# A change to a kernel

A Trainium2 kernel in raw Bass. Each change is traced through the code before it is run; then its result is given, and at the end why.

## The kernel

This version passes the check below. Parts that the changes do not touch are left out, as marked.

~~~python
from contextlib import ExitStack
import numpy as np
import concourse.bass as bass
from concourse import mybir
F32 = mybir.dt.float32
BF16 = mybir.dt.bfloat16
U32 = mybir.dt.uint32
ALU = mybir.AluOpType
ACT = mybir.ActivationFunctionType
AXX = mybir.AxisListType.X
P = 128
BATCH, SEQ = 8, 256
TOKENS = BATCH * SEQ
CHUNK = 512
NCHUNK = TOKENS // CHUNK
PER = CHUNK // SEQ
BANK = 512
BANKS = 8
MASKED = -3.0e38
DEPTH, L0_HEADS, L0_DIM, WINDOW = 2, 8, 64, 64
INNER = L0_HEADS * L0_DIM
# ... lines 22 to 24 left out
HEADS, KD = 16, P // 16
# ... lines 26 to 28 left out
    at, out = 0, {}
# ... lines 30 to 39 left out
COL = {n: i for i, n in enumerate(COLUMNS)}
# ... lines 41 to 50 stand in the diff
W, W_N = {}, {}
for _l in range(DEPTH):
    W[f"L0f{_l}"], W_N[f"L0f{_l}"] = packed([("qkv", 3 * INNER), ("wo", INNER),
# ... lines 54 to 64 left out
        self.sem, self.base = sem, base
# ... lines 66 to 69 left out
        self.eng, self.sem, self.n = eng, sem, 0
    def did(self, inst):
        inst.then_inc(self.sem, 1)
        self.n += 1
    def wait_ge(self):
        self.eng.wait_ge(self.sem, self.n)
class Arena:
    def __init__(self, whole, columns):
        self.whole, self.columns, self.used = whole, columns, 0
    def take(self, columns, rows=P):
        at = self.used
# ... lines 81 to 83 left out
    def take_bf16(self, columns, rows=P):
# ... lines 85 to 91 left out
class Kern:
    def __init__(self, nc, ctx, ins, out):
        self.nc, self.ctx, self.ins, self.out = nc, ctx, ins, out
        self.X = self.sbuf("residual", [P, TOKENS])
# ... lines 96 to 102 stand in the diff
        self.masks_b = self.sbuf("masks_b", [P, MASKS_N], BF16)
        self.minus = self.sbuf("minus", [PARTS * HEADS, SEQ], BF16)
        self.probs = self.sbuf("probs", [P, 16 * BATCH])
        self.arena_n = 28032 + 10 * P + P
        self.whole = self.sbuf("arena", [P, self.arena_n])
        self.ps = ctx.enter_context(nc.psum_tensor("ps", [P, BANKS, BANK], F32))
# ... lines 109 to 120 stand in the diff
        return self.ctx.enter_context(self.nc.sbuf_tensor(name, shape, dtype))
# ... lines 122 to 132 left out
    def K(self, name):
        at, n = CONST[name]
        return self.const[:, at:at + n]
    def C(self, name):
        return self.cols[:, COL[name]:COL[name] + 1]
    def wp(self, group, name):
        at, n = W[group][name]
        return self.wt[group][:, at:at + n]
    def mm(self, o, lhsT, rhs, start=True, stop=True):
        return self.nc.tensor.matmul(o, lhsT, rhs, start=start, stop=stop, skip_group_check=True)
# ... lines 143 to 147 left out
    def sig(self, name, per):
        return self.k.flag(name, per)
    def wait_ge(self, eng, flag, n):
        if n > 0:
            eng.wait_ge(flag.sem, flag.at(n))
# ... lines 153 to 169 left out
        self.src, self.dst, self.eps, self.sq, self.sd, self.scale, self.shift = src, dst, eps, sq, sd, scale, shift
# ... lines 171 to 173 left out
    def sig(self, name, per):
        return self.k.flag(f"{self.tag}_{name}", per)
# ... lines 176 to 186 left out
        k, S, sd = self.k, self.k.nc.scalar, self.sd[:, chunk(c)]
# ... lines 188 to 190 left out
        S.activation(sd, sd, ACT.Exp, scale=-0.5).then_inc(self.inverted.sem, 1)
    def finish(self, eng, ch, c):
        k, x, V, d = self.k, self.k.ps[:, self.centers[c], :], self.k.nc.vector, self.dst[:, chunk(c)]
# ... lines 194 to 201 left out
    def tensor(self, eng, src_ready=None):
# ... lines 203 to 216 left out
    def vector(self, eng, ch, each=None):
# ... lines 218 to 229 left out
class L0Norm(Stage):
# ... lines 231 to 249 left out
    def vector(self, eng, ch):
# ... lines 251 to 255 left out
        self.attend.shift_high(eng, 0)
# ... lines 257 to 263 stand in the diff
        a = self.arena
# ... lines 265 to 273 left out
        self.prob = [a.take(4 * SEQ).rearrange("p (j t s) -> p j t s", j=4, t=2) for _ in range(2)]
        self.probT = [a.take(2 * SEQ).rearrange("p (j t s) -> p j t s", j=2, t=2) for _ in range(4)]
        self.oT = [a.take(4 * SEQ).rearrange("p (j s) -> p j s", j=4) for _ in range(2)]
        self.spare = self.prob[1].rearrange("p j t s -> p (j t s)").rearrange("p (t s) -> p t s", t=2)
        self.rn = [a.take(64).rearrange("p (x m) -> p x m", x=4) for _ in range(2)]
        self.mx, self.negm, self.total, self.rinv = ([a.take(8) for _ in range(2)] for _ in range(4))
        C, N, G = NCHUNK, self.BLOCKS * NCHUNK, self.GROUPS
        self.low_shifted, self.high_shifted = self.sig("low_shifted", C), self.sig("high_shifted", C)
        self.projected, self.squared, self.rotated, self.placed = (self.sig(n, N) for n in ("projected", "squared", "rotated", "placed"))
        self.norm_summed, self.norm_copied, self.columned = (self.sig(n, C) for n in ("norm_summed", "norm_copied", "columned"))
        self.rooted, self.rn_ready, self.mixed = (self.sig(n, k_) for n, k_ in (("rooted", C), ("rn_ready", C), ("mixed", 32 * BATCH)))
# ... lines 285 to 310 stand in the diff
        return self.prod[(n + 1) % 3], 2 * ((n - 3) // 2 + 1)
    def read(self, eng, n):
        self.wait_ge(eng, self.squared, min(n, self.BLOCKS * NCHUNK))
        self.wait_ge(eng, self.rotated, min(n, self.BLOCKS * NCHUNK))
# ... lines 315 to 318 left out
    def project(self, eng, G, second):
# ... lines 320 to 325 left out
        if n < self.BLOCKS:
# ... lines 327 to 339 stand in the diff
        k = self.k
        self.wait_ge(eng, self.squared, self.BLOCKS * (c + 1))
        self.wait_ge(eng, self.normed, 4 * c)
        for half in range(2):
            for m in range(4):
# ... lines 345 to 384 stand in the diff
        b, g = G // 2, G % 2
        self.wait_ge(eng, self.turn_copied, 2 * G + 2)
        self.wait_ge(eng, self.mixed, 32 * (b + 1))
        va = self.va[b % 3]
        for p in range(2):
            pt = self.probT[(2 * G + p) % 4]
            for x, (t, s0, n) in enumerate(((0, 0, P), (1, 0, WINDOW), (1, WINDOW, WINDOW))):
                for j in range(2):
                    h, at = 4 * g + 2 * p + j, p * SEQ + t * P + s0
                    o = mm(k.ps[L0_DIM * j:L0_DIM * (j + 1), 6, at:at + n], va[:, x, h * L0_DIM:(h + 1) * L0_DIM], pt[:, j, t, s0:s0 + n])
# ... lines 395 to 403 stand in the diff
        if self.r < DEPTH:
            eng.wait_ge(k.loaded[self.w], 16)
        for G in self.steps():
# ... lines 407 to 423 stand in the diff
                self.value(eng, self.value_at(G))
# ... lines 425 to 427 left out
                    o = k.nc.tensor.transpose(ps[:, 7, x * P:(x + 1) * P], self.sums[:, x * P:(x + 1) * P], k.K("ident"))
# ... lines 429 to 439 left out
            if G == self.GROUPS:
# ... lines 441 to 448 stand in the diff
                self.glu.norm.mean(eng, 2)
    def center(self, eng, c):
        self.wait_ge(eng, self.exped, 2 * self.GROUPS)
        self.read(eng, self.BLOCKS * NCHUNK)
        self.wait_ge(eng, self.v_copied, self.TILES * NCHUNK)
        self.glu.wait_shifted(eng, c)
        self.glu.norm.center(c)
    def shift_next(self, eng, c):
        self.wait_ge(eng, self.valued, self.TILES * NCHUNK)
        self.wait_ge(eng, self.rotated, self.BLOCKS * NCHUNK)
        self.wait_ge(eng, self.added, PER * (c + 1))
    def spread_norms(self, eng, c, b):
        k = self.k
        self.wait_ge(eng, self.widened, PER * c + b + 1)
        self.wait_ge(eng, self.clamped, c + 1)
        self.wait_ge(eng, self.normed, 2 * (PER * c + b))
        for g in range(2):
            for t in range(2):
                at, wide = g * SEQ + t * P, (2 * t + g) * P
                o = k.nc.tensor.transpose(k.ps[:, 7, at:at + P], self.wide[b][:, wide:wide + P], k.K("ident"))
        o.then_inc(self.spread.sem, 1)
    def exps(self, eng, G, p):
        k, S = self.k, self.k.nc.scalar
# ... lines 472 to 476 left out
# ... lines 477 to 483 stand in the diff
        n = 2 * self.pair_at(G) + second
        c, i = n // self.BLOCKS, n % self.BLOCKS
        self.wait_ge(eng, self.rotated, n + 1)
        self.wait_ge(eng, self.norm_summed, c)
        if i >= 4:
            self.wait_ge(eng, self.spread, PER * c)
        self.k.nc.scalar.activation(self.sq[i], self.k.ps[:, self.block_bank(n), :], ACT.Square).then_inc(self.squared.sem, 1)
    def shift_low(self, eng, c):
        self.wait_ge(eng, self.valued, self.TILES * (c - 1))
        shift_scalar(self.k.nc.scalar, self.k.X0[:, chunk(c)], self.H[c % 2], slice(0, CHUNK)).then_inc(self.low_shifted.sem, 1)
    def scalar(self, eng, ch):
        k, ps, S = self.k, self.k.ps, self.k.nc.scalar
        S.preload_act_table_set("natural_log_exp_and_others")
        for G in self.steps():
# ... lines 498 to 503 left out
            if c is not None:
                rn = self.rn[c % 2]
                self.wait_ge(eng, self.clamped, c + 1)
                S.activation(rn, self.norms2, ACT.Ln, bias=k.C("zero")).then_inc(self.logged.sem, 1)
                self.wait_ge(eng, self.logged, c + 1)
                S.activation(rn, rn, ACT.Exp, scale=-0.5).then_inc(self.rooted.sem, 1)
# ... lines 510 to 518 left out
            if self.live(G - 1):
# ... lines 520 to 522 left out
                S.activation(self.oT[b % 2][:, 2 * g:2 * g + 2, :], ps[:, 6, :].rearrange("p (j s) -> p j s", j=2), ACT.Copy).then_inc(self.o_copied.sem, 1)
# ... lines 524 to 537 left out
    def rotate(self, eng, G, second):
# ... lines 539 to 541 left out
        prod, placed = self.prod_at(n)
        self.wait_ge(eng, self.placed, placed)
        x = self.k.ps[:, self.block_bank(n), :].rearrange("p (b s) -> p b s", b=PER).unsqueeze(1).to_broadcast([P, 2, PER, SEQ])
        tab = self.tabs[2 * (i // 4) + i % 2].unsqueeze(2).to_broadcast([P, 2, PER, SEQ])
        self.k.nc.vector.tensor_tensor(prod.rearrange("p t (b s) -> p t b s", b=PER), x, tab, ALU.mult).then_inc(self.rotated.sem, 1)
    def value_copy(self, eng, v):
        b = v // 2
        self.wait_ge(eng, self.valued, v + 1)
        self.wait_ge(eng, self.weighed, 2 * (b - 2))
        self.k.nc.vector.tensor_copy(self.va[b % 3][:, 2 * (v % 2), :], self.k.ps[:, self.value_bank(v), :]).then_inc(self.v_copied.sem, 1)
    def make_table(self, x):
        k, V, half = self.k, self.k.nc.vector, x % 2
        name = "qk"[x // 2]
        tab, col = self.tabs[x], k.C(f"L0_{name}s{self.l}_{half}")
        V.tensor_scalar(tab[:, 0, :], k.K(f"cos_{name}"), col, None, ALU.mult)
        V.tensor_scalar(tab[:, 1, :], k.K(f"sin_{name}"), col, -1.0 if half else 1.0, ALU.mult, ALU.mult)
# ... lines 558 to 564 stand in the diff
        self.k.nc.vector.reciprocal(self.rinv[G % 2][:, at:at + 4], self.total[G % 2][:, at:at + 4]).then_inc(self.inverted.sem, 1)
    def shift_high(self, eng, c):
        self.wait_ge(eng, self.valued, self.TILES * (c - 1))
        dv, sv = seqs(self.H[c % 2][64:P, :]), seqs(self.k.X0[64:P, chunk(c)])
        V = self.k.nc.vector
        V.memset(dv[:, :, 0:1], 0.0)
        V.tensor_copy(dv[:, :, 1:SEQ], sv[:, :, 0:SEQ - 1]).then_inc(self.high_shifted.sem, 1)
    def vector(self, eng, ch):
# ... lines 573 to 586 stand in the diff
            b = self.batch_at(G)
# ... lines 588 to 594 stand in the diff
                V.tensor_scalar(self.norms2.rearrange("p x (m d) -> p x m d", m=4), rows, 1e-24, None, ALU.max).then_inc(self.clamped.sem, 1)
# ... lines 596 to 600 left out
                self.turn_copy(eng, 2 * G - 1)
# ... lines 602 to 621 stand in the diff
                for x in range(2):
# ... lines 623 to 628 left out
    def refine(self, eng, ch, c):
        V, rn, s, t = self.k.nc.vector, self.rn[c % 2], self.norms2, self.trial
        self.wait_ge(eng, self.rooted, c + 1)
        ch.did(V.scalar_tensor_tensor(t, s, -0.5, rn, ALU.mult, ALU.mult))
        ch.wait_ge()
        ch.did(V.tensor_tensor(t, t, rn, ALU.mult))
        ch.wait_ge()
        V.scalar_tensor_tensor(rn, t, 1.5, rn, ALU.add, ALU.mult).then_inc(self.rn_ready.sem, 1)
    def norm_keys(self, eng, c, b):
        for g in range(2):
            kb = self.y[c % 2][:, 4 + 2 * g:6 + 2 * g, b * SEQ:(b + 1) * SEQ]
            self.wait_ge(eng, self.spread, PER * c + b + 1)
            self.wait_ge(eng, self.placed, self.BLOCKS * (c + 1))
            sp = self.k.ps[:, 7, g * SEQ:(g + 1) * SEQ].unsqueeze(1).to_broadcast([P, 2, SEQ])
            self.k.nc.vector.tensor_tensor(kb, kb, sp, ALU.mult).then_inc(self.normed.sem, 1)
    def place(self, eng, z):
        G, c, i = self.k.nc.gpsimd, z // 4, 2 * (z % 4)
# ... lines 646 to 652 stand in the diff
        G, p = q // 2, q % 2
        pr = self.prob[G % 2][:, 2 * p:2 * p + 2].rearrange("p j t s -> p (j t) s")
# ... lines 655 to 663 left out
    def sync(self, eng):
        for b in range(BATCH):
            va = self.va[b % 3]
            self.wait_ge(eng, self.v_copied, 2 * b + 2)
# ... lines 668 to 672 left out
        for G in self.steps():
# ... lines 674 to 683 left out
class L0Glu(Stage):
# ... lines 685 to 695 left out
        self.down, self.added = self.sig("down", NCHUNK), self.sig("added", NCHUNK)
# ... lines 697 to 704 left out
        k, ps, mm = self.k, self.k.ps, self.k.mm
# ... lines 706 to 727 left out
    def scalar(self, eng, ch):
        k, ps, S = self.k, self.k.ps, self.k.nc.scalar
        self.shift_low(3)
        for c in range(NCHUNK):
            for j, (at, n) in enumerate(HID_BLOCKS):
# ... lines 733 to 744 left out
                S.activation(self.g[u % 2][0:n, :], ps[0:n, 2 * (u % 2) + 1, :], ACT.Gelu,
                             bias=k.C(f"L0_b1{self.l}_{3 + j}")[0:n, :]).then_inc(self.gelued.sem, 1)
    def vector(self, eng, ch):
        k, ps, V = self.k, self.k.ps, self.k.nc.vector
# ... lines 749 to 776 left out
class L0Scan(Stage):
# ... lines 778 to 785 left out
        self.keys, self.values, self.queries = (self.sig(n, NCHUNK) for n in ("keys", "values", "queries"))
        self.copied = self.sig("copied", 2 * NCHUNK)
        self.keyed, self.added = self.sig("keyed", 2 * NCHUNK), self.sig("added", NCHUNK)
        self.weighed, self.out, self.done = self.sig("weighed", 2 * NCHUNK), self.sig("out", NCHUNK), self.sig("done", NCHUNK)
    def tensor(self, eng, ch):
        k, ps, mm = self.k, self.k.ps, self.k.mm
# ... lines 792 to 824 left out
        k, ps, S = self.k, self.k.ps, self.k.nc.scalar
# ... lines 826 to 833 left out
    def vector(self, eng, ch):
        k, ps, V = self.k, self.k.ps, self.k.nc.vector
# ... lines 836 to 839 left out
        for n in range(NCHUNK + 1):
# ... lines 841 to 856 left out
            if c >= 0:
                X = k.X[:, chunk(c)]
# ... lines 859 to 861 left out
        G = self.k.nc.gpsimd
# ... lines 863 to 876 left out
        self.down, self.copied, self.added = (self.sig(n, NCHUNK) for n in ("down", "copied", "added"))
        self.spiked, self.counted = (self.sig(n, SPIKE_STEPS * NCHUNK) for n in ("spiked", "counted"))
    def tensor(self, eng, ch):
        k, ps, mm = self.k, self.k.ps, self.k.mm
# ... lines 881 to 913 left out
        for x, at in enumerate(((1, 4), (2, 4), (3, 2))):
# ... lines 915 to 919 left out
        for x, at in enumerate(((2, 1), (3, 1), (3, 3))):
# ... lines 921 to 932 left out
        k, ps, S = self.k, self.k.ps, self.k.nc.scalar
# ... lines 934 to 954 left out
        k, V = self.k, self.k.nc.vector
# ... lines 956 to 987 left out
class SmallHeads(Stage):
    PAIRS, QUADS, LAG = HEADS // 2, HEADS // 4, 25
    STACKS, ROWS = STACKS, KD * len(SLOTS)
    NORM_CENTERS, NORM_SQUARES, NORM_MEANS, NORM_INVERTS, NORM_FINISHES = (4, 6, 12), (25, 29, 30), (29, 38, 41), (31, 42, 44), (40, 44, 45)
    next = None
    def __init__(self, k, name, group, tag, members, causal):
        super().__init__(k, name)
        a = self.arena
        self.group, self.tag, self.members, self.units, self.causal = group, tag, members, BATCH * members, causal
        self.h = a.take(TOKENS)
        self.whole = [a.take(TOKENS) for _ in range(self.STACKS)]
# ... lines 999 to 1006 left out
        self.mx = [a.take(2 * HEADS).rearrange("p (t h) -> p t h", t=2) for _ in range(2)]
# ... lines 1008 to 1017 left out
        U, H = self.units, HEADS
        self.cleared, self.opened = self.sig("cleared", 1), self.sig("opened", 1)
        self.projected, self.biased, self.low = (self.sig(n, U) for n in ("projected", "biased", "low"))
        self.valued, self.v_copied = self.sig("valued", U), self.sig("v_copied", U)
        self.scored, self.topped = self.sig("scored", H * U), self.sig("topped", H * U)
        self.mx_split, self.mx_turned, self.mx_copied = (self.sig(n, U) for n in ("mx_split", "mx_turned", "mx_copied"))
        self.shifted, self.exped, self.selected = self.sig("shifted", H * U), self.sig("exped", H * U), self.sig("selected", self.PAIRS * U)
# ... lines 1025 to 1027 left out
        self.summed, self.added = self.sig("summed", BATCH), self.sig("added", BATCH)
# ... lines 1029 to 1045 left out
        return steps.index(t) if self.next is not None and t in steps else None
# ... lines 1047 to 1060 left out
    def project(self, eng, u):
        k, ms, bs = self.k, self.member(u), self.tokens(u)
# ... lines 1063 to 1067 left out
    def bias(self, eng, u):
# ... lines 1069 to 1074 left out
    def heads_tensor(self, eng):
        k_, ps, mm, T, U = self.k, self.k.ps, self.k.mm, self.k.nc.tensor, self.units
        for s, k, i in self.steps():
# ... lines 1078 to 1123 left out
            if self.is_unit(k):
                e, q, kk = i % 2, self.q[k % self.STACKS], self.kk[k % self.STACKS]
                rows = slice(64 * e, 64 * e + self.ROWS)
# ... lines 1127 to 1130 left out
                for t in range(2):
                    keys = SEQ if t else self.n1
# ... lines 1133 to 1135 left out
            if g is not None:
# ... lines 1137 to 1142 left out
                for t, (st, cnt, at) in enumerate(((0, SEQ, 0), (SEQ - self.n1, self.n1, SEQ))):
                    for e in range(2):
                        rows = slice(64 * e, 64 * e + self.ROWS + PARTS)
# ... lines 1146 to 1176 left out
        k_, ps, S = self.k, self.k.ps, self.k.nc.scalar
# ... lines 1178 to 1222 left out
    def heads_vector(self, eng, ch):
        ps, V = self.k.ps, self.k.nc.vector
        for s, k, i in self.steps():
            if self.is_unit(k):
# ... lines 1227 to 1230 left out
                mx = self.mx[k % 2][:, :, at:at + 1]
# ... lines 1232 to 1238 left out
            if i == 5 and self.is_unit(u):
                self.wait_ge(eng, self.turned, u + 1)
                rows = ps[:, 7, :].rearrange("p (a d) -> p a d", d=32)[:, :, 0:2 * (KD + 1)].rearrange("p a (j d) -> p a j d", j=2)
# ... lines 1242 to 1256 left out
    def heads_gpsimd(self, eng, ch):
        G, U = self.k.nc.gpsimd, self.units
        for s, k, i in self.steps():
# ... lines 1260 to 1265 left out
            if i == 0 and self.is_unit(u):
                mx, parts = self.mx[u % 2], self.mx_parts[u % 2]
                self.wait_ge(eng, self.topped, HEADS * (u + 1))
                self.wait_ge(eng, self.mx_turned, u - 1)
                mx = mx.rearrange("p t (e g) -> p (t e) g", e=2)
# ... lines 1271 to 1294 left out
    def sync(self, eng):
        U = self.units
        for k in range(-2, U + 1):
# ... lines 1298 to 1305 left out
            if self.is_unit(u):
# ... lines 1307 to 1319 left out
                rows = scratch.rearrange("a (r e g) s -> e (a r) (g s)", g=self.PAIRS, e=2)
# ... lines 1321 to 1337 left out
        G = self.k.nc.gpsimd
# ... lines 1339 to 1346 left out
class L1Attend(SmallHeads):
# ... lines 1348 to 1403 left out
    def out_vector(self, b):
        X = self.k.X[:, b * SEQ:(b + 1) * SEQ]
# ... lines 1406 to 1417 left out
        k, ps, mm = self.k, self.k.ps, self.k.mm
# ... lines 1419 to 1434 left out
        k, ps, S = self.k, self.k.ps, self.k.nc.scalar
# ... lines 1436 to 1449 left out
        k, V = self.k, self.k.nc.vector
# ... lines 1451 to 1491 left out
        k, ps, mm = self.k, self.k.ps, self.k.mm
# ... lines 1493 to 1538 left out
        S = self.k.nc.scalar
# ... lines 1540 to 1543 left out
        S.activation(cos_out, cos_out, ACT.Sin, bias=self.quarter, scale=-1.0).then_inc(self.sined.sem, 1)
    def scalar(self, eng, ch):
        k, ps, S = self.k, self.k.ps, self.k.nc.scalar
# ... lines 1547 to 1582 left out
        V = self.k.nc.vector
# ... lines 1584 to 1595 left out
        k, V = self.k, self.k.nc.vector
# ... lines 1597 to 1603 left out
        V, mag = self.k.nc.vector, self.mag[:, chunk(n)]
# ... lines 1605 to 1610 left out
        V, x = self.k.nc.vector, self.k.X[:, chunk(c)]
# ... lines 1612 to 1614 left out
        k, ps, V = self.k, self.k.ps, self.k.nc.vector
# ... lines 1616 to 1618 left out
        ch.did(V.tensor_scalar(self.phi, k.K("pos"), k.C("ph"), None, ALU.mult))
# ... lines 1620 to 1679 left out
        G = self.k.nc.gpsimd
# ... lines 1681 to 1709 left out
        k, ps, mm = self.k, self.k.ps, self.k.mm
# ... lines 1711 to 1722 left out
        k, ps, S = self.k, self.k.ps, self.k.nc.scalar
# ... lines 1724 to 1737 left out
        k, ps, V = self.k, self.k.ps, self.k.nc.vector
# ... lines 1739 to 1763 left out
class Router:
    def __init__(self, stage, n, lo, e, probs, rep, mean, small):
        self.s, self.n, self.lo, self.e, self.probs, self.rep, self.mean, self.small = stage, n, lo, e, probs, rep, mean, small
        self.meaned, self.summed, self.shifted, self.exped = (stage.sig(x, 1) for x in ("route_meaned", "route_summed", "route_shifted", "route_exped"))
# ... lines 1768 to 1780 left out
    def vector(self, eng, ch):
        s, k, V, e, mx = self.s, self.s.k, self.s.k.nc.vector, self.e, self.small
# ... lines 1783 to 1804 left out
class L3Attend(SmallHeads):
# ... lines 1806 to 1809 left out
        self.first = Norm(k, k.X, k.X0, "eps5", *work, means=(1, 3, 5, 3), tag="first_norm")
# ... lines 1811 to 1875 left out
        k, V = self.k, self.k.nc.vector
# ... lines 1877 to 1914 left out
    def out_vector(self, b):
        X0 = self.k.X0[:, b * SEQ:(b + 1) * SEQ]
        self.k.nc.vector.scalar_tensor_tensor(X0, self.k.ps[:, 7, 0:SEQ], self.bop[:, b:b + 1], X0, ALU.add, ALU.add).then_inc(self.added.sem, 1)
AHEAD = 3
class L3Experts(Stage):
# ... lines 1920 to 1940 left out
        self.added, self.merged = self.sig("added", BATCH), self.sig("merged", BATCH)
        self.arrived, self.picked = self.sig("arrived", 16 * EXPERTS), self.sig("picked", N)
    def tensor(self, eng, ch):
        k, ps, mm = self.k, self.k.ps, self.k.mm
# ... lines 1945 to 1975 left out
    def vector(self, eng, ch):
# ... lines 1977 to 2022 left out
        for n in range(N + 2):
# ... lines 2024 to 2030 left out
            if u >= 0 and u % TOP_K == TOP_K - 1:
                b = u // TOP_K
                bs = slice(b * SEQ, (b + 1) * SEQ)
# ... lines 2034 to 2036 left out
                V.scalar_tensor_tensor(k.X[:, bs], k.X0[:, bs], 0.5, k.X[:, bs], ALU.mult, ALU.add).then_inc(self.merged.sem, 1)
# ... lines 2038 to 2041 left out
    def sync(self, eng):
        for e in range(EXPERTS):
            eng.dma_start(self.experts[:, e * EXPERT_N:(e + 1) * EXPERT_N], self.k.ins["experts"][e * P:(e + 1) * P]).then_inc(self.arrived.sem, 16)
        if self.is_last:
            for c in range(NCHUNK):
                self.wait_ge(eng, self.merged, PER * (c + 1))
# ... lines 2048 to 2058 left out
def program(nc, ins, out, stages=tuple(range(12))):
    with ExitStack() as ctx:
# ... lines 2061 to 2070 left out
        with nc.Block() as block:
            @block.sync
# ... lines 2073 to 2081 stand in the diff
                eng.wait_ge(k.minus_set, 1)
# ... lines 2083 to 2092 left out
                for sem in k.loaded.values():
                    eng.wait_ge(sem, 16)
# ... lines 2095 to 2103 stand in the diff
                    eng.drain().then_inc(k.stage_over, 1)
            @block.scalar
            def _(eng):
                ch = Chain(eng, k.scalar_step)
                for n in ("x", "const", "cols"):
                    eng.wait_ge(k.loaded[n], 16)
                for n, s in enumerate(plan):
                    begin(eng, n)
                    s.scalar(eng, ch)
# ... lines 2113 to 2124 stand in the diff
                    eng.drain().then_inc(k.stage_over, 1)
            @block.gpsimd
# ... lines 2127 to 2133 stand in the diff
                    eng.drain().then_inc(k.stage_over, 1)
def constants():
    c = {}
    eye = np.eye(P)
    c["ident"], c["mean"] = eye, np.full((P, P), 1.0 / P)
    c["center"] = eye - 1.0 / P
# ... lines 2140 to 2152 stand in the diff
    t = np.arange(SEQ, dtype=f4)
# ... lines 2154 to 2158 left out
    four = lambda a: np.concatenate([a.T] * 4, 0)
    c["cos_q"], c["sin_q"] = four(8.0 * np.cos(fr) * sc), four(8.0 * np.sin(fr) * sc)
# ... lines 2161 to 2167 stand in the diff
    d = {x: np.zeros((P, P)) for x in ("dft_k1", "dft_k2", "dft_v1", "dft_v2", "idft1", "idft2")}
# ... lines 2169 to 2187 left out
def layout(a):
# ... lines 2189 to 2193 left out
    for l in range(DEPTH):
# ... lines 2195 to 2205 left out
        wo = a["L0_ffn_wo"][l].reshape(4, P, P).transpose(1, 0, 2).reshape(P, INNER)
# ... lines 2207 to 2227 left out
    low = np.concatenate([a["L2_ffn_V_r"].T, a["L2_ffn_C"].T], 1)
# ... lines 2229 to 2238 left out
    g["L3m"] = [np.concatenate([by_feature(m) for m in perm(a["L3_ffn_mha_wq"])], 1),
# ... lines 2240 to 2242 left out
                np.broadcast_to(a["L3_ffn_mha_rb"], (P, M_EXPERTS)), np.broadcast_to(a["L3_ffn_ffn_rb"], (P, EXPERTS))]
    experts = np.concatenate([a["L3_ffn_fw1"], a["L3_ffn_fw2"].reshape(EXPERTS, 2, P, P).transpose(0, 2, 1, 3).reshape(EXPERTS, P, FF)], 2)
# ... lines 2245 to 2259 stand in the diff
    for n, parts in g.items():
        out[n] = np.concatenate(parts, 1)
    return {n: np.ascontiguousarray(v, dtype=f) for n, v in out.items()}
def kernel(**inputs):
# ... lines 2264 to 2267 left out
    ins = {n: nc.dram_tensor(f"in_{n}", v.shape, F32, kind="ExternalInput").ap() for n, v in arrays.items()}
# ... lines 2269 to 2272 left out
~~~

## The check

Each version is built for the chip and then run in the instruction-level simulator with its race detector on. The run must end, and the outputs must be finite and agree with the reference within bounds. A version can fail by a data race, a semaphore race, a deadlock, NaN or inf, wrong values, a read of memory that it has not written, or a refusal by the build. The simulator fills memory that was never written with NaN and refuses most reads of bytes that still belong to an earlier tile.

## Change 1, to the kernel above

~~~diff
--- before.py
+++ after.py
@@ -41,10 +41,11 @@
 ROUTE = M_EXPERTS + EXPERTS
 CONST, CONST_N = packed([("ident", P), ("center", P), ("mean", P),
                          ("cos_q", SEQ), ("sin_q", SEQ), ("cos_k", SEQ), ("sin_k", SEQ),
-                         ("pos", SEQ), ("headsum", 32), ("meanrow", 16), ("dft_k1", P), ("dft_k2", P), ("dft_v1", P), ("dft_v2", P),
+                         ("pos", SEQ), ("headsum", 32), ("dft_k1", P), ("dft_k2", P), ("dft_v1", P), ("dft_v2", P),
                          ("idft1", P), ("idft2", P), ("earlier", EXPERTS * EXPERTS), ("expert_row", EXPERTS)])
-MASKS_N = 6 * P + SEQ
-TILEROW_N = 4 * P
+LOCAL, LOCAL_N = 3 * P, 7 * 64
+SHIFTED = LOCAL + 2 * LOCAL_N
+MASKS_N = SHIFTED + 96
 PARTS, STACKS = 3, 4
 SLOTS = ((0, 2), (1, 1), (2, 0), (0, 1), (1, 0), (0, 0))
 RUNS = ((0, 3 * KD, PARTS * KD), (3, 2 * KD, (PARTS + 1) * KD), (5, KD + PARTS, (PARTS + 2) * KD))
@@ -96,7 +97,6 @@
         self.X0 = self.sbuf("stream", [P, TOKENS])
         self.const = self.sbuf("const", [P, CONST_N])
         self.cols = self.sbuf("cols", [P, len(COLUMNS)])
-        self.tilerow = self.sbuf("tilerow", [4, TILEROW_N])
         self.low = self.sbuf("low_rank", [RANK, 2 * P])
         self.wt = {n: self.sbuf(f"w_{n}", [P, k]) for n, k in W_N.items()}
         self.ident_b = self.sbuf("ident_b", [P, P], BF16)
@@ -109,12 +109,14 @@
         self.scratch = nc.dram_tensor("scratch", (STACKS, 2 * (PARTS + 2), P, SEQ), BF16, kind="Internal").ap()
         self.sems, self.raised, self.runs = {}, {}, {}
         self.stage_over = self.sem("stage_over")
-        self.loaded = {n: self.sem(f"loaded_{n}") for n in ("x", "const", "masks", "cols", "tilerow", "low", *W_N)}
+        self.loaded = {n: self.sem(f"loaded_{n}") for n in ("x", "const", "masks", "cols", "low", *W_N)}
         self.ready = self.sem("tables_ready")
         self.stored, self.minus_set, self.minus_stored = (self.sem(n) for n in ("stored", "minus_set", "minus_stored"))
         self.vector_step, self.scalar_step, self.pool_step = (self.sem(n) for n in ("vector_step", "scalar_step", "pool_step"))
-        self.mask_q, self.mask_k = self.masks_b[:, 0:3 * P], self.masks_b[:, 3 * P:6 * P]
-        self.local = self.masks_b[:, 6 * P:6 * P + SEQ]
+        self.masks_f = self.whole[:, 4 * TOKENS:4 * TOKENS + MASKS_N]
+        self.mask_q = self.masks_b[:, 0:LOCAL]
+        self.local = [self.masks_b[:, LOCAL + x * LOCAL_N:LOCAL + (x + 1) * LOCAL_N] for x in range(2)]
+        self.shifted = [self.masks_b[:, SHIFTED + 32 - 32 * x:SHIFTED + 96 - 32 * x] for x in range(2)]
     def sem(self, name):
         return self.ctx.enter_context(self.nc.semaphore(name))
     def sbuf(self, name, shape, dtype=F32):
@@ -257,7 +259,7 @@
         for c in range(1, NCHUNK):
             n.finish(eng, ch, c)
 class L0Attend(Stage):
-    GROUPS, BLOCKS, TILES = 2 * BATCH, 8, 4
+    GROUPS, BLOCKS, TILES, OUT_AWAY, LATE = 2 * BATCH, 8, 4, 5, 10
     glu = None
     def __init__(self, k, l):
         super().__init__(k, "l0_attend")
@@ -285,26 +287,27 @@
         self.clamped, self.logged = self.sig("clamped", C), self.sig("logged", C)
         self.widened, self.spread, self.normed = self.sig("widened", BATCH), self.sig("spread", BATCH), self.sig("normed", G)
         self.valued, self.v_copied = self.sig("valued", self.TILES * C), self.sig("v_copied", self.TILES * C)
+        self.half_scored = self.sig("half_scored", G - self.LATE)
         self.scored, self.topped, self.weighed, self.o_copied = (self.sig(n, G) for n in ("scored", "topped", "weighed", "o_copied"))
         self.exped, self.inverted, self.scaled, self.turned, self.turn_copied = (
             self.sig(n, 2 * G) for n in ("exped", "inverted", "scaled", "turned", "turn_copied"))
         self.summed, self.added = self.sig("summed", BATCH), self.sig("added", BATCH)
     def steps(self):
-        return range(-5, self.GROUPS + 3)
+        return range(-6, self.GROUPS + 3)
     def pair_at(self, G):
-        return G + 5 if G + 5 < 4 * NCHUNK else None
+        return G + 6 if G + 6 < 4 * NCHUNK else None
     def value_at(self, G):
-        return G + 3 if 2 <= G + 3 < 2 * BATCH else None
+        return G + 3 if 1 <= G + 3 < 2 * BATCH else None
     def normed_at(self, G):
-        return (G + 1) // 4 if G % 4 == 3 and 0 <= G + 1 < self.GROUPS else None
-    def keyed_at(self, G):
-        return self.normed_at(G - 1)
+        return (G + 2) // 4 if G % 4 == 2 and 0 <= G + 2 < self.GROUPS else None
+    def keyed_at(self, G, b):
+        return self.normed_at(G - 1 - b)
     def shifted_at(self, G):
-        return (G + 2) // 4 + 1 if G % 4 == 2 and (G + 2) // 4 + 1 < NCHUNK else None
+        return (G + 7) // 4 if G % 4 == 1 and (G + 7) // 4 < NCHUNK else None
     def block_bank(self, n):
         return n % 4 if n < self.BLOCKS else 4 + (n // 2 + 1 + n % 2) % 2
     def value_bank(self, v):
-        return 4 + v % 2
+        return 4 + (v + 1) % 2
     def prod_at(self, n):
         if n < self.BLOCKS:
             return (self.prod + [self.spare])[n % 4], 2 * ((n - 4) // 2 + 1)
@@ -327,13 +330,13 @@
             self.read(eng, n - 3)
         else:
             self.read(eng, n - (2 if second else 0))
-            self.wait_ge(eng, self.v_copied, z - 1 if second else z - 2)
+            self.wait_ge(eng, self.v_copied, z - 2 if second else z - 3)
         k.mm(k.ps[:, self.block_bank(n), :], k.wp(self.w, "qkv")[:, i * P:(i + 1) * P], self.H[c % 2]).then_inc(self.projected.sem, 1)
     def value(self, eng, v):
         k = self.k
         c, at = v // self.TILES, v % self.TILES * P
-        if v > 2:
-            self.read(eng, 2 * (v + 1) + 1)
+        if v > 1:
+            self.read(eng, 2 * v + 5)
         self.wait_ge(eng, self.v_copied, v - 1)
         k.mm(k.ps[:, self.value_bank(v), :], self.H[c % 2][:, at:at + P], k.wp(self.w, "qkv")[:, 2 * INNER:3 * INNER]).then_inc(self.valued.sem, 1)
     def norm_sums(self, eng, c):
@@ -345,40 +348,70 @@
                 o = k.mm(k.ps[32 * m:32 * m + 32, 7, :], k.K("headsum"), self.sq[2 * m + half], start=half == 0, stop=half == 1)
         o.then_inc(self.norm_summed.sem, 1)
     def score(self, eng, G):
-        k, ps, mm = self.k, self.k.ps, self.k.mm
+        k, mm = self.k, self.k.mm
         b, g, at = G // 2, G % 2, G // 2 % PER * SEQ
         y = self.y[b // PER % 2]
-        self.wait_ge(eng, self.placed, self.BLOCKS * (b // PER) + 4)
-        self.wait_ge(eng, self.normed, G + 1)
-        self.wait_ge(eng, self.exped, 2 * G)
-        for j in range(4):
-            mm(ps[:, j, 0:SEQ], k.ident_b[:], k.local, stop=False)
-        for half in range(2):
-            for j in range(4):
-                rows = slice(32 * j, 32 * j + 32)
-                mm(ps[:, j, 0:P], y[rows, 2 * g + half, at:at + P], y[rows, 4 + 2 * g + half, at:at + P], start=False, stop=half == 1)
-        for half in range(2):
-            for w in range(2):
-                q0 = at + P + w * WINDOW
-                for j in range(4):
-                    rows = slice(32 * j, 32 * j + 32)
-                    o = mm(ps[w * WINDOW:(w + 1) * WINDOW, j, P:SEQ], y[rows, 2 * g + half, q0:q0 + WINDOW], self.keys(y[rows, 4 + 2 * g + half, at:at + SEQ], w),
-                           start=False, stop=half == 1)
+        if G < 2:
+            self.wait_ge(eng, self.normed, G + 1)
+        if self.r == 0 and G == 0:
+            eng.wait_ge(k.ready, 1)
+        self.wait_ge(eng, self.exped, 2 * (G - 1 if self.late(G) and self.late(G - 1) else G))
+        for js in ((0, 1), (2, 3)) if self.late(G) else ((0, 1, 2, 3),):
+            if js == (2, 3):
+                o.then_inc(self.half_scored.sem, 1)
+                self.wait_ge(eng, self.half_scored, G - self.LATE + 1)
+            for x in range(2):
+                for w in range(2):
+                    for j in js:
+                        rows = slice(32 * j, 32 * j + 32)
+                        mm(self.scores(G, j)[w * WINDOW:(w + 1) * WINDOW], k.shifted[x][rows], k.local[x][rows, 3 * WINDOW * w:3 * WINDOW * w + SEQ], start=x == 0, stop=False)
+            self.wait_ge(eng, self.placed, self.BLOCKS * (b // PER) + 4)
+            self.wait_ge(eng, self.normed, G + 1)
+            for t in range(2):
+                for half in range(2):
+                    for w in range(2):
+                        q0 = at + t * P + w * WINDOW
+                        for j in js:
+                            rows = slice(32 * j, 32 * j + 32)
+                            kb = y[rows, 4 + 2 * g + half, at:at + SEQ]
+                            o = mm(self.scores(G, j)[w * WINDOW:(w + 1) * WINDOW, t * P:(t + 1) * P], y[rows, 2 * g + half, q0:q0 + WINDOW],
+                                   self.keys(kb, w) if t else kb[:, 0:P], start=False, stop=half == 1)
         o.then_inc(self.scored.sem, 1)
+    def late(self, G):
+        return G >= self.LATE
+    def scores(self, G, j):
+        if self.late(G):
+            return self.k.ps[:, 2 * (G % 2) + j % 2, j // 2 * SEQ:(j // 2 + 1) * SEQ]
+        return self.k.ps[:, j, 0:SEQ]
+    def all_scores(self, G):
+        ps = self.k.ps
+        if self.late(G):
+            return ps[:, 2 * (G % 2):2 * (G % 2) + 2, :].rearrange("p x (y t s) -> p y x t s", y=2, t=2)
+        return ps[:, 0:4, 0:SEQ].rearrange("p (y x) (t s) -> p y x t s", y=2, t=2)
     def keys(self, y, w):
         parts = y.rearrange("p (x s) -> p x s", s=WINDOW)
         return parts[:, 2:4] if w else parts[:, 2:0:-1]
+    def turn_bank(self, q):
+        G = q // 2 + 1
+        return 4 + (G + 1) % 2 if q % 2 and G >= self.LATE else 6
+    def out_bank(self, b):
+        return 7 if b >= self.OUT_AWAY else 6
     def turn(self, eng, q):
         k, G, p = self.k, q // 2, q % 2
         self.wait_ge(eng, self.scaled, q + 1)
-        if p:
+        bank = self.turn_bank(q)
+        if bank != 6:
+            self.read(eng, self.BLOCKS * NCHUNK)
+            self.wait_ge(eng, self.v_copied, min(G + 4, self.TILES * NCHUNK))
+            self.wait_ge(eng, self.turn_copied, q - 1)
+        elif p:
             self.wait_ge(eng, self.turn_copied, q)
         else:
             self.wait_ge(eng, self.o_copied, G)
-        self.wait_ge(eng, self.added, (G - 1) // 2)
+            self.wait_ge(eng, self.added, min((G - 1) // 2, self.OUT_AWAY))
         for j in range(2):
             for t in range(2):
-                o = k.nc.tensor.transpose(k.ps[:, 6, (2 * j + t) * P:(2 * j + t + 1) * P], self.prob[G % 2][:, 2 * p + j, t, :], k.K("ident"))
+                o = k.nc.tensor.transpose(k.ps[:, bank, (2 * j + t) * P:(2 * j + t + 1) * P], self.prob[G % 2][:, 2 * p + j, t, :], k.K("ident"))
         o.then_inc(self.turned.sem, 1)
     def weigh(self, eng, G):
         k, mm = self.k, self.k.mm
@@ -395,9 +428,13 @@
         o.then_inc(self.weighed.sem, 1)
     def sum_heads(self, eng, b):
         k = self.k
-        self.wait_ge(eng, self.o_copied, min(2 * b + 3, self.GROUPS))
+        self.wait_ge(eng, self.o_copied, 2 * b + 2 if b >= self.OUT_AWAY else 2 * b + 3)
+        if b == self.OUT_AWAY:
+            self.wait_ge(eng, self.normed, self.GROUPS)
+        elif b > self.OUT_AWAY:
+            self.wait_ge(eng, self.added, b)
         for j in range(4):
-            o = k.mm(k.ps[:, 6, 0:SEQ], k.wp(self.w, "wo")[:, j * P:(j + 1) * P], self.oT[b % 2][:, j, :], start=j == 0, stop=j == 3)
+            o = k.mm(k.ps[:, self.out_bank(b), 0:SEQ], k.wp(self.w, "wo")[:, j * P:(j + 1) * P], self.oT[b % 2][:, j, :], start=j == 0, stop=j == 3)
         o.then_inc(self.summed.sem, 1)
     def tensor(self, eng, ch):
         k, ps = self.k, self.k.ps
@@ -407,17 +444,17 @@
             c = self.normed_at(G)
             if self.live(G):
                 self.score(eng, G)
-            if self.keyed_at(G) is not None:
-                self.spread_norms(eng, self.keyed_at(G), 1)
+            for x in range(2):
+                if self.keyed_at(G, x) is not None:
+                    self.spread_norms(eng, self.keyed_at(G, x), x)
             if G == self.GROUPS:
                 self.center(eng, 1)
             if self.batch_at(G) is not None:
                 self.sum_heads(eng, self.batch_at(G))
             if G == self.GROUPS:
                 self.glu.norm.mean(eng, 0)
-            if G == -1:
-                for v in range(2):
-                    self.value(eng, v)
+            if G == -2:
+                self.value(eng, 0)
             if c is not None:
                 self.norm_sums(eng, c)
             if self.value_at(G) is not None:
@@ -441,8 +478,6 @@
                 self.glu.norm.mean(eng, 1)
             if self.live(G - 1):
                 self.weigh(eng, G - 1)
-            if c is not None:
-                self.spread_norms(eng, c, 0)
             if G == self.GROUPS - 1:
                 self.center(eng, 0)
             if G == self.GROUPS:
@@ -477,7 +512,7 @@
         for j in (2 * p, 2 * p + 1):
             for t in range(2):
                 at = 2 * j + t
-                o = S.activation(self.prob[G % 2][:, j, t, :], k.ps[:, j, t * P:(t + 1) * P], ACT.Exp, bias=self.negm[G % 2][:, at:at + 1],
+                o = S.activation(self.prob[G % 2][:, j, t, :], self.scores(G, j)[:, t * P:(t + 1) * P], ACT.Exp, bias=self.negm[G % 2][:, at:at + 1],
                                  scale=rn[:, 2 * (b % PER) + t, 4 * g + j:4 * g + j + 1], accum_out=self.total[G % 2][:, at:at + 1])
         o.then_inc(self.exped.sem, 1)
     def square(self, eng, G, second):
@@ -558,7 +593,7 @@
     def turn_copy(self, eng, q):
         self.wait_ge(eng, self.turned, q + 1)
         self.wait_ge(eng, self.weighed, (q - 4) // 2 + 1)
-        self.k.nc.vector.tensor_copy(self.probT[q % 4].rearrange("p j t s -> p (j t s)"), self.k.ps[:, 6, :]).then_inc(self.turn_copied.sem, 1)
+        self.k.nc.vector.tensor_copy(self.probT[q % 4].rearrange("p j t s -> p (j t s)"), self.k.ps[:, self.turn_bank(q), :]).then_inc(self.turn_copied.sem, 1)
     def invert(self, eng, ch, q):
         G, at = q // 2, q % 2 * 4
         self.wait_ge(eng, self.exped, q + 1)
@@ -573,14 +608,13 @@
         k, ps, V, l = self.k, self.k.ps, self.k.nc.vector, self.l
         for G in self.steps():
             c = self.normed_at(G)
-            if G == -1:
-                for v in range(2):
-                    self.value_copy(eng, v)
+            if G == -2:
+                self.value_copy(eng, 0)
             if self.live(G):
                 b, g = G // 2, G % 2
                 rq = self.rn[b // PER % 2][:, 2 * (b % PER):2 * (b % PER) + 2, 4 * g:4 * g + 4].rearrange("p t j -> p j t")
                 self.wait_ge(eng, self.scored, G + 1)
-                ch.did(V.tensor_reduce(self.mx[G % 2], ps[:, 0:4, 0:SEQ].rearrange("p j (t s) -> p j t s", t=2), AXX, ALU.max))
+                ch.did(V.tensor_reduce(self.mx[G % 2].rearrange("p (y x t) -> p y x t", y=2, x=2), self.all_scores(G), AXX, ALU.max))
                 ch.wait_ge()
                 V.scalar_tensor_tensor(self.negm[G % 2].rearrange("p (j t) -> p j t", t=2), self.mx[G % 2].rearrange("p (j t) -> p j t", t=2), -1.0, rq,
                                        ALU.mult, ALU.mult).then_inc(self.topped.sem, 1)
@@ -588,7 +622,7 @@
             if b is not None:
                 bs = slice(b * SEQ, (b + 1) * SEQ)
                 self.wait_ge(eng, self.summed, b + 1)
-                V.tensor_tensor(k.X0[:, bs], k.X0[:, bs], ps[:, 6, 0:SEQ], ALU.add).then_inc(self.added.sem, 1)
+                V.tensor_tensor(k.X0[:, bs], k.X0[:, bs], ps[:, self.out_bank(b), 0:SEQ], ALU.add).then_inc(self.added.sem, 1)
             if c is not None:
                 rows = ps[:, 7, :].rearrange("p (x m d) -> p x m d", x=4, m=4)[:, :, :, 0:4]
                 self.wait_ge(eng, self.columned, c + 1)
@@ -602,20 +636,19 @@
             if G == self.GROUPS:
                 for x in range(2):
                     self.glu.norm.finish(eng, ch, x)
-            if self.keyed_at(G) is not None:
-                self.norm_keys(eng, self.keyed_at(G), 1)
+            for x in range(2):
+                if self.keyed_at(G, x) is not None:
+                    self.norm_keys(eng, self.keyed_at(G, x), x)
             if self.live(G):
                 self.invert(eng, ch, 2 * G)
-            if c is not None:
-                self.refine(eng, ch, c)
             if self.pair_at(G) is not None:
                 self.rotate(eng, G, 0)
             if self.live(G):
                 self.invert(eng, ch, 2 * G + 1)
+            if c is not None:
+                self.refine(eng, ch, c)
             if self.pair_at(G) is not None:
                 self.rotate(eng, G, 1)
-            if c is not None:
-                self.norm_keys(eng, c, 0)
             if self.shifted_at(G) is not None:
                 self.shift_high(eng, self.shifted_at(G))
             if G == self.GROUPS - 2:
@@ -646,7 +679,7 @@
         first, second = self.prod_at(2 * z)[0], self.prod_at(2 * z + 1)[0]
         y = self.y[c % 2]
         self.wait_ge(eng, self.rotated, 2 * z + 2)
-        self.wait_ge(eng, self.scored, 4 * (c - 1))
+        self.wait_ge(eng, self.scored, 4 * (c - 1) - (z % 2 == 0))
         G.tensor_tensor(y[:, i, :], first[:, 0, :], second[:, 1, :], ALU.add).then_inc(self.placed.sem, 1)
         G.tensor_tensor(y[:, i + 1, :], second[:, 0, :], first[:, 1, :], ALU.add).then_inc(self.placed.sem, 1)
     def scale(self, eng, q):
@@ -2073,9 +2106,8 @@
             def _(eng):
                 eng.dma_start(k.X[:], ins["x"]).then_inc(k.loaded["x"], 16)
                 eng.dma_start(k.const[:], ins["const"]).then_inc(k.loaded["const"], 16)
-                eng.dma_start(k.whole[:, 0:MASKS_N], ins["masks"]).then_inc(k.loaded["masks"], 16)
+                eng.dma_start(k.masks_f[:], ins["masks"]).then_inc(k.loaded["masks"], 16)
                 eng.dma_start(k.cols[:], ins["cols"]).then_inc(k.loaded["cols"], 16)
-                eng.dma_start(k.tilerow[:], ins["tilerow"]).then_inc(k.loaded["tilerow"], 16)
                 eng.dma_start(k.low[:], ins["low"]).then_inc(k.loaded["low"], 16)
                 for n in ("L0f0", "L0f1", "L0a", "L1f", "L1a", "L2", "L3a", "L3m"):
                     eng.dma_start(k.wt[n][:], ins[n]).then_inc(k.loaded[n], 16)
@@ -2095,9 +2127,8 @@
             @block.tensor
             def _(eng):
                 ch = None
-                for n in ("x", "const", "tilerow"):
+                for n in ("x", "const"):
                     eng.wait_ge(k.loaded[n], 16)
-                eng.wait_ge(k.ready, 1)
                 for n, s in enumerate(plan):
                     begin(eng, n)
                     s.tensor(eng, ch)
@@ -2113,12 +2144,9 @@
                     eng.drain().then_inc(k.stage_over, 1)
             @block.vector
             def _(eng):
-                V = nc.vector
                 ch = Chain(eng, k.vector_step)
-                for n in ("x", "const", "cols", "masks"):
+                for n in ("x", "const", "cols"):
                     eng.wait_ge(k.loaded[n], 16)
-                V.tensor_copy(k.ident_b[:], k.K("ident"))
-                V.tensor_copy(k.masks_b[:], k.whole[:, 0:MASKS_N]).then_inc(k.ready, 1)
                 for n, s in enumerate(plan):
                     begin(eng, n)
                     s.vector(eng, ch)
@@ -2127,7 +2155,10 @@
             def _(eng):
                 ch = Chain(eng, k.pool_step)
                 nc.gpsimd.memset(k.minus[:], -1.0).then_inc(k.minus_set, 1)
-                eng.wait_ge(k.loaded["const"], 16)
+                for n in ("const", "masks"):
+                    eng.wait_ge(k.loaded[n], 16)
+                nc.gpsimd.tensor_copy(k.ident_b[:], k.K("ident"))
+                nc.gpsimd.tensor_copy(k.masks_b[:], k.masks_f[:]).then_inc(k.ready, 1)
                 for n, s in enumerate(plan):
                     begin(eng, n)
                     s.gpsimd(eng, ch)
@@ -2140,13 +2171,13 @@
     i, j = np.arange(P)[:, None], np.arange(P)[None, :]
     causal = np.where(j > i, MASKED, 0.0)
     c["mask_q"] = np.concatenate([causal, np.zeros((P, P)), causal], 1)
-    c["mask_k"] = np.concatenate([causal.T, np.zeros((P, P)), causal.T], 1)
-    key = np.arange(P)[None, :]
-    first = np.where((i < key) | (i > key + WINDOW), MASKED, 0.0)
-    inside = i % WINDOW
-    later = np.where((key > inside + WINDOW) | (key < inside), MASKED, 0.0)
-    later = np.where(i < WINDOW, np.roll(later, WINDOW, 1), later)
-    c["masks"] = np.concatenate([c.pop("mask_q"), c.pop("mask_k"), first, later], 1)
+    inside, key = (np.arange(P) % 32)[:, None], np.arange(WINDOW)[None, :]
+    tables = []
+    for x in range(2):
+        own, before = np.where(key > inside + 32 * x, MASKED, 0.0), np.where(key < inside + 32 * x, MASKED, 0.0)
+        tables += [own, np.full((P, WINDOW), MASKED), own, before, own, before, own]
+    shift = np.concatenate([np.zeros((P, 32)), np.tile(np.eye(32), (4, 1)), np.zeros((P, 32))], 1)
+    c["masks"] = np.concatenate([c.pop("mask_q"), *tables, shift], 1)
     f4 = np.float32
     half = np.arange(0, L0_DIM, 2, dtype=f4)
     inv_freq = (f4(1.0) / f4(10000.0) ** (half / f4(L0_DIM))).astype(f4)
@@ -2161,7 +2192,6 @@
     c["cos_k"], c["sin_k"] = four(np.cos(fr) / sc), four(np.sin(fr) / sc)
     c["pos"] = np.broadcast_to(t, (P, SEQ))
     c["headsum"] = np.where(i // 32 == np.arange(32)[None, :], 1.0, 0.0)
-    c["meanrow"] = np.broadcast_to(np.eye(4).reshape(1, 16) / P, (P, 16))
     n = np.arange(16)
     re = np.array([np.cos(2 * np.pi * f * n / 16) for f in range(9)])
     im = np.array([-np.sin(2 * np.pi * f * n / 16) for f in range(9)])
@@ -2245,15 +2275,11 @@
     col["eps5"], col["eps6"], col["eps8"], col["zero"] = (np.full(P, e) for e in (1e-5, 1e-6, 1e-8, 0.0))
     c = constants()
     col["partition"] = np.arange(P)
-    tilerow = np.zeros((4, 4, P))
-    for t in range(4):
-        tilerow[t, t] = 1.0
     out = {
         "x": a["L0_attn_x"].reshape(TOKENS, P).T,
         "const": np.concatenate([c[n] for n in CONST], 1),
         "masks": c["masks"],
         "cols": np.stack([col[n] for n in COLUMNS], 1),
-        "tilerow": tilerow.reshape(4, TILEROW_N),
         "low": low,
         "experts": experts.reshape(EXPERTS * P, EXPERT_N),
     }
~~~

### Trace

1. Hunks in order.
 - Constants: `meanrow` leaves CONST. `MASKS_N` = 384 + 2·448 + 96 = 1376 (was 1024).
 - Buffers: `tilerow` goes. The fp32 masks move to arena columns 8192..9567, and `local[x]` and `shifted[x]` are new views.
 - L0Attend: `OUT_AWAY`=5, `LATE`=10, `half_scored`; steps start at -6; the `*_at` maps and the value banks shift.
 - `project`, `value`: new counts. `score`: masks come from 32-row tables; late groups use two banks.
 - `turn`: late odd q use banks 4/5. `sum_heads`: b≥5 uses bank 7.
 - Orders in `tensor` and `vector`; `place` waits one less for even z.
 - Prologue: Pool makes `ident_b` and `masks_b`; TensorE waits `ready` only in `score`.

2. Mask shapes. Each x gives `own, MASKED, own, before, own, before, own`, 7·64 = 448. The shift block is [0, eye, 0], 96 wide. `shifted[0]` starts 32 in: [eye, 0], output rows 0..31. `shifted[1]` starts at 0: [0, eye], rows 32..63. The sum 384+896+96 matches.

3. Mask values. w=0 takes columns 0..255: own, MASKED, own, before. t=0 queries 0..63 see keys 0..63 causally and none of 64..127. t=1 uses `parts[:, 2:0:-1]`, blocks 2 then 1: own, before. w=1 takes 192..447: before, own, before, own, matching keys 0..127 and `parts[:, 2:4]`. `before` masks key < inside, so distance 64 stays allowed, as in the old `i > key + WINDOW`. Values agree.

4. Accumulation flags. `start=x == 0` clears one bank over two quadrants; x=1 adds zeros or its rows. In late groups j and j+2 share a bank. Does the start of j=2 destroy j=0? `js` is outermost, so j=0 is finished, and the Trainium skill's PSUM page says that start clears bits, not data. It survives.

5. Row tiles. j=0 and j=2 are different row tiles in one bank, which may not write together. `o.then_inc(self.half_scored.sem, 1)` followed by `wait_ge(..., G - self.LATE + 1)` separates them: 1 for G=10, 6 for G=15, against six increments. Early groups keep bank j for tile j.

6. Score bank reuse. G=10 waits exped 20, all groups to 9. G=11 also waits 20; its banks 2,3 were last read by group 9. G=12 waits 22, so group 10 has left banks 0,1. `all_scores` late has free steps 256, 512, 128, 1 (y, x, t, s), and the output index 4y+2x+t = 2j+t. Four free dimensions fit the four-pair operand form. ScalarE exps of G-1 and the VectorE reduce of G touch different banks.

7. Projections and values, banks 4/5. Step -2: v=0 bank 5, v=1 bank 4, n=8 bank 5 (waits v_copied 1), n=9 bank 4 (waits 2). Step -1: v=2 bank 5, `read` 9 covers n=8; n=10 bank 4 reads 10; n=11 bank 5 waits v_copied 3. Step 0: v=3 bank 4, `read` 11 covers n=10; n=12 bank 5 waits v_copied 3. The pattern repeats by parity.

8. H buffers. `shifted_at` gives c=1,2,3 at G=-3,1,5. c=2 waits valued 4, v=3 being in step 0; c=3 waits 8, v=7 in step 4. The pairs using them start at -2, 2, 6.

9. Norm chain. `normed_at` gives c=0..3 at -2, 2, 6, 10, when squares 8(c+1) have been issued. Keys follow at +1 and +2. Score 0 needs normed 1 from step -1; score 2 needs 3 from step 0; score 4 needs 5 from step 3. `square` n=12 in step 0 waits spread 2, and TensorE issues that spread before the projection. Where `widened` is raised is left out.

10. `place`. Even z writes y 0,1 or 4,5, the g=0 blocks. Group 4(c-1)-1 is odd and reads 2,3,6,7, so one less is exact. z=8 waits scored 3 (step 2); z=9 waits 4 (step 3). `rotate` n=21 waits placed 20, reached by z=9. No cycle appears.

11. Turn banks. q=19 → bank 5, q=21 → 4, q=23 → 5, q=31 → 5. q=19 waits all squares and rotates plus v_copied 13, and v=12 was bank 5's last value. q=21 waits 14, covering v=13 in bank 4. In reverse, does v=14 in bank 5 wait for q=19's copy? `value` itself waits v_copied 13 and, through `read`, all squares and rotates, none of which covers that copy, but `weigh(9)` at the end of step 10 waits turn_copied 20 on the same queue ahead of it. v=15 is covered by `weigh(10)`. The turn calls are left out; `turn_copy(eng, 2 * G - 1)` places them in step G.

12. Bank 6. Even q still waits o_copied G and added up to 5, covering b=0..4. Late odd q are elsewhere, and `weigh` waits for both copies. Early odd q follow an even q that carried the `added` wait.

13. Bank 7. b=5 waits normed 16, available after step 12, plus o_copied 12. b=6 and b=7 wait added b, so each sum is read before the next. The banks of `glu.norm` are left out. `center` waits on banks 0..5 only, and `mean(eng, 2)` follows the last `weigh`, which has both last turns copied. A bank 4/5/7 use by center 1 or means 0 and 1 cannot be settled here.

14. Prologue. `ready` is waited at r=0, G=0 before the first table read, so later TensorE readers are behind it. Each Pool core is FIFO, so completion of the second copy covers `ident_b`. Pool reads arena columns 8192..9567 after `loaded["masks"]`; stage 0 on VectorE and ScalarE no longer waits for that copy. Which buffer lies there is in left-out lines. If Pool's own y, it is safe; if an early VectorE buffer, a race. Remaining uses of `tilerow`, `meanrow` and `mask_k` cannot be seen either.

15. Space: 2048 B of `tilerow` and 64 B of const leave, 704 B of masks arrive; the total falls.

16. Weighing: every printed reuse closes. The riskiest new access is the odd turn in banks 4/5, closed by the `read` and `v_copied` waits one way and by `weigh`'s `turn_copied` wait the other. What remains is the unseen owner of the mask staging columns, which would give a data race. The forecast is a pass.

Verdict before the run: it passes the check (chance of passing: 77 in 100).

### Result

The version passed the check.

## Why change 1 passed

A near version failed with a data race:

~~~text
PsumBankConflict: PSUM bank conflict (core 0): PE WRITE(ps) and the earlier Activation READ(ps) both use PSUM bank 0, partitions 0-31, and nothing orders them: the earlier instruction is Activation instruction #31 and engine PE is only synchronized with Activation instructions through #29.
Prior Instruction I-14969 : ACT Activation out=[dt.float32@arena_set+23168:[[29440, 128], [1, 128]], dt.float32@arena_set+29345:[[29440, 128], [1, 1]]] in=[dt.float32@ps_set+128:[[4096, 128], [1, 128]], dt.float32@arena_set+29329:[[29440, 128], [1, 1]], dt.float32@arena_set+29200:[[29440, 128], [1, 1]], 0] func=ActivationFunctionType.Exp 
[cut]
~~~

From that version to this one (the hunks that bear on the fault; 3 others are left out):

~~~diff
--- before.py
+++ after.py
@@ -260,5 +260,5 @@
             n.finish(eng, ch, c)
 class L0Attend(Stage):
-    GROUPS, BLOCKS, TILES = 2 * BATCH, 8, 4
+    GROUPS, BLOCKS, TILES, OUT_AWAY, LATE = 2 * BATCH, 8, 4, 5, 10
     glu = None
     def __init__(self, k, l):
@@ -288,4 +288,5 @@
         self.widened, self.spread, self.normed = self.sig("widened", BATCH), self.sig("spread", BATCH), self.sig("normed", G)
         self.valued, self.v_copied = self.sig("valued", self.TILES * C), self.sig("v_copied", self.TILES * C)
+        self.half_scored = self.sig("half_scored", G - self.LATE)
         self.scored, self.topped, self.weighed, self.o_copied = (self.sig(n, G) for n in ("scored", "topped", "weighed", "o_copied"))
         self.exped, self.inverted, self.scaled, self.turned, self.turn_copied = (
@@ -348,46 +349,68 @@
         o.then_inc(self.norm_summed.sem, 1)
     def score(self, eng, G):
-        k, ps, mm = self.k, self.k.ps, self.k.mm
+        k, mm = self.k, self.k.mm
         b, g, at = G // 2, G % 2, G // 2 % PER * SEQ
         y = self.y[b // PER % 2]
-        self.wait_ge(eng, self.exped, 2 * (G - 1))
         if G < 2:
             self.wait_ge(eng, self.normed, G + 1)
         if self.r == 0 and G == 0:
             eng.wait_ge(k.ready, 1)
-        s0 = self.score_at(G)
-        for x in range(2):
-            for w in range(2):
-                for j in range(4):
-                    rows = slice(32 * j, 32 * j + 32)
-                    mm(ps[w * WINDOW:(w + 1) * WINDOW, j, s0:s0 + SEQ], k.shifted[x][rows], k.local[x][rows, 3 * WINDOW * w:3 * WINDOW * w + SEQ], start=x == 0, stop=False)
-        self.wait_ge(eng, self.placed, self.BLOCKS * (b // PER) + 4)
-        self.wait_ge(eng, self.normed, G + 1)
-        for t in range(2):
-            for half in range(2):
+        self.wait_ge(eng, self.exped, 2 * (G - 1 if self.late(G) and self.late(G - 1) else G))
+        for js in ((0, 1), (2, 3)) if self.late(G) else ((0, 1, 2, 3),):
+            if js == (2, 3):
+                o.then_inc(self.half_scored.sem, 1)
+                self.wait_ge(eng, self.half_scored, G - self.LATE + 1)
+            for x in range(2):
                 for w in range(2):
-                    q0 = at + t * P + w * WINDOW
-                    for j in range(4):
+                    for j in js:
                         rows = slice(32 * j, 32 * j + 32)
-                        kb = y[rows, 4 + 2 * g + half, at:at + SEQ]
-                        o = mm(ps[w * WINDOW:(w + 1) * WINDOW, j, s0 + t * P:s0 + (t + 1) * P], y[rows, 2 * g + half, q0:q0 + WINDOW],
-                               self.keys(kb, w) if t else kb[:, 0:P], start=False, stop=half == 1)
+                        mm(self.scores(G, j)[w * WINDOW:(w + 1) * WINDOW], k.shifted[x][rows], k.local[x][rows, 3 * WINDOW * w:3 * WINDOW * w + SEQ], start=x == 0, stop=False)
+            self.wait_ge(eng, self.placed, self.BLOCKS * (b // PER) + 4)
+            self.wait_ge(eng, self.normed, G + 1)
+            for t in range(2):
+                for half in range(2):
+                    for w in range(2):
+                        q0 = at + t * P + w * WINDOW
+                        for j in js:
+                            rows = slice(32 * j, 32 * j + 32)
+                            kb = y[rows, 4 + 2 * g + half, at:at + SEQ]
+                            o = mm(self.scores(G, j)[w * WINDOW:(w + 1) * WINDOW, t * P:(t + 1) * P], y[rows, 2 * g + half, q0:q0 + WINDOW],
+                                   self.keys(kb, w) if t else kb[:, 0:P], start=False, stop=half == 1)
         o.then_inc(self.scored.sem, 1)
-    def score_at(self, G):
-        return G % 2 * SEQ
+    def late(self, G):
+        return G >= self.LATE
+    def scores(self, G, j):
+        if self.late(G):
+            return self.k.ps[:, 2 * (G % 2) + j % 2, j // 2 * SEQ:(j // 2 + 1) * SEQ]
+        return self.k.ps[:, j, 0:SEQ]
+    def all_scores(self, G):
+        ps = self.k.ps
+        if self.late(G):
+            return ps[:, 2 * (G % 2):2 * (G % 2) + 2, :].rearrange("p x (y t s) -> p y x t s", y=2, t=2)
+        return ps[:, 0:4, 0:SEQ].rearrange("p (y x) (t s) -> p y x t s", y=2, t=2)
     def keys(self, y, w):
         parts = y.rearrange("p (x s) -> p x s", s=WINDOW)
         return parts[:, 2:4] if w else parts[:, 2:0:-1]
+    def turn_bank(self, q):
+        G = q // 2 + 1
+        return 4 + (G + 1) % 2 if q % 2 and G >= self.LATE else 6
+    def out_bank(self, b):
+        return 7 if b >= self.OUT_AWAY else 6
     def turn(self, eng, q):
         k, G, p = self.k, q // 2, q % 2
         self.wait_ge(eng, self.scaled, q + 1)
-        if p:
+        bank = self.turn_bank(q)
+        if bank != 6:
+            self.read(eng, self.BLOCKS * NCHUNK)
+            self.wait_ge(eng, self.v_copied, min(G + 4, self.TILES * NCHUNK))
+            self.wait_ge(eng, self.turn_copied, q - 1)
+        elif p:
             self.wait_ge(eng, self.turn_copied, q)
         else:
             self.wait_ge(eng, self.o_copied, G)
-        self.wait_ge(eng, self.added, (G - 1) // 2)
+            self.wait_ge(eng, self.added, min((G - 1) // 2, self.OUT_AWAY))
         for j in range(2):
             for t in range(2):
-                o = k.nc.tensor.transpose(k.ps[:, 6, (2 * j + t) * P:(2 * j + t + 1) * P], self.prob[G % 2][:, 2 * p + j, t, :], k.K("ident"))
+                o = k.nc.tensor.transpose(k.ps[:, bank, (2 * j + t) * P:(2 * j + t + 1) * P], self.prob[G % 2][:, 2 * p + j, t, :], k.K("ident"))
         o.then_inc(self.turned.sem, 1)
     def weigh(self, eng, G):
@@ -486,5 +513,5 @@
             for t in range(2):
                 at = 2 * j + t
-                o = S.activation(self.prob[G % 2][:, j, t, :], k.ps[:, j, self.score_at(G) + t * P:self.score_at(G) + (t + 1) * P], ACT.Exp, bias=self.negm[G % 2][:, at:at + 1],
+                o = S.activation(self.prob[G % 2][:, j, t, :], self.scores(G, j)[:, t * P:(t + 1) * P], ACT.Exp, bias=self.negm[G % 2][:, at:at + 1],
                                  scale=rn[:, 2 * (b % PER) + t, 4 * g + j:4 * g + j + 1], accum_out=self.total[G % 2][:, at:at + 1])
         o.then_inc(self.exped.sem, 1)
@@ -588,5 +615,5 @@
                 rq = self.rn[b // PER % 2][:, 2 * (b % PER):2 * (b % PER) + 2, 4 * g:4 * g + 4].rearrange("p t j -> p j t")
                 self.wait_ge(eng, self.scored, G + 1)
-                ch.did(V.tensor_reduce(self.mx[G % 2], ps[:, 0:4, self.score_at(G):self.score_at(G) + SEQ].rearrange("p j (t s) -> p j t s", t=2), AXX, ALU.max))
+                ch.did(V.tensor_reduce(self.mx[G % 2].rearrange("p (y x t) -> p y x t", y=2, x=2), self.all_scores(G), AXX, ALU.max))
                 ch.wait_ge()
                 V.scalar_tensor_tensor(self.negm[G % 2].rearrange("p (j t) -> p j t", t=2), self.mx[G % 2].rearrange("p (j t) -> p j t", t=2), -1.0, rq,
~~~

The riskiest place is a score matmul issued while ScalarE still exponentiates the previous group. In the near version `score` waited only `self.exped, 2 * (G - 1)`, and `score_at` alternated column halves of the same banks 0 to 3. Group G's matmuls could therefore write a bank that group G-1's `S.activation` was still reading, in other columns. The message shows this: an Exp reads `ps_set+128` (bank 0, j=0, t=1, an even group), and PE is synchronized only through Activation #29 while the read is #31. The PE instruction is not printed; it is likely the next odd group's mask matmul at column 256.

The rule comes from the message and the Trainium skill's PSUM page: two engines must be ordered per bank and 32-partition quadrant, and disjoint columns do not help.

This version waits `exped` 2G for groups 0 to 10. From group 11 it waits 2(G-1), but `scores` uses banks 0,1 for even groups and 2,3 for odd ones, so the group still being read lies in other banks. Sharing a bank between row tiles j and j+2 is made safe by the `half_scored` wait. What the chip does with this version is not run.

The trace in hindsight. The forecast was right. Step 6 decided it: G=10 and G=11 both wait `exped` 20, G=12 waits 22, and adjacent late groups use different banks. Step 5 closes the new sharing of banks between row tiles, with six `half_scored` increments. Step 16 names the odd turn in banks 4/5 as the riskiest access; the near version's run shows the score banks broke, and step 6 had closed those. Steps 9, 11, 13 and 14 rested partly on left-out lines. For the checker, the pass settles the owner of the mask staging columns, the `glu.norm` banks, and any leftover use of `tilerow`, `meanrow` or `mask_k`.

To carry over. When a wait is loosened so that one engine fills PSUM for the next group while another still reads the last, check that the two groups use different banks or quadrants, because different columns of one bank are not enough. If the new layout puts two PE row tiles of one tiling mode in one bank and quadrant, look for a wait or an explicit drain between them.
